# A change to a kernel

A Trainium2 kernel in raw Bass. Each change is traced through the code before it is run; then its result is given, and at the end why.

## The kernel

This version passes the check below. Parts that the changes do not touch are left out, as marked.

~~~python
import numpy as np
import concourse.bass as bass
from concourse import mybir
from contextlib import ExitStack
F32 = mybir.dt.float32
BF16 = mybir.dt.bfloat16
I32 = mybir.dt.int32
ALU = mybir.AluOpType
ACT = mybir.ActivationFunctionType
AX = mybir.AxisListType.X
P = 128
NB, T, D = 8, 256, 512
N = NB * T
NT = N // P
KC = D // P
NH, NG, HD = 8, 4, 64
BLK, NBLK = 16, 257
NPHYS = 16 * NBLK
SEQ = BLK * NBLK
WIN = 256
NJ = 2 * WIN
NC = NJ // P
KW = WIN + P
SB = NJ // BLK + 1
SW = T // BLK + 1
SCALE = 256.0 ** -0.5
RMS_EPS = 1e-6
THETA = 10000.0
NE = 8
NS = 4096
ST = NS // P
NTILE = (2 * N + NE * (P - 1)) // P
PAIRS = (NTILE + 1) // 2
BOTH, LAST = (0, 1), tuple(range(NTILE - 2 * (PAIRS - 1)))
REGION = N + P
ROWS = NE * REGION + NE * P
CELLS = D * D
MW = 3
RANK = 16
BIG = 1e30
NQK = NH + NG
QK = NQK * HD
HEADS = (0, 2, 1, 3, 4, 6, 5, 7)
def words(region, off, dims, dt=F32, parts=P):
    n = int(np.prod(dims))
    a = region[0:parts, off:off + n]
    if dt != F32:
        a = a.bitcast(dt)
    if len(dims) == 1:
        return a
    names = "abcd"[:len(dims)]
    return a.rearrange(f"p ({' '.join(names)}) -> p {' '.join(names)}",
                       **{c: int(d) for c, d in zip(names[1:], dims[1:])})
def program(nc, d):
    ctx = ExitStack()
    with ctx:
        def sb(name, shape, dt=F32):
            return ctx.enter_context(nc.sbuf_tensor(name, shape, dt))
        def sem(name):
            return ctx.enter_context(nc.semaphore(name))
        def sem2(name):
            return [sem(name + "_0"), sem(name + "_1")]
        R1 = sb("R1", [P, 16384])
        R2 = sb("R2", [P, 16384])
        R3 = sb("R3", [P, 8192])
        R4 = sb("R4", [P, 8192])
# ... lines 67 to 104 left out
        mask = words(R2, 8960, [2, KW])
        key_bias = words(R2, 9728, [2, KW])
        o_sb = words(R2, 10496, [D])
        o_t = words(R2, 11008, [KC, P])
        stage = words(R2, 11520, [2048])
        w_o = words(R4, 0, [KC, D])
        w0_t = words(R4, 2048, [KC, D])
        kv = [words(R4, 4096 + 2048 * s, [NC, D]) for s in range(2)]
        m_w = words(R1, 0, [KC, NE, D])
        a_rows = words(R3, 0, [NT, D])
        xs_in = [words(R3, 512 * s, [D]) for s in range(2)]
        xs_t = [words(R3, 1024 + 512 * s, [KC, P]) for s in range(2)]
        h_sb = [words(R3, 2048 + 512 * s, [D]) for s in range(2)]
        h_t = [words(R3, 3072 + 512 * s, [KC, P]) for s in range(2)]
        y_sb = [words(R3, 4096 + 512 * s, [D]) for s in range(2)]
        yb = [words(R3, 5120 + 512 * s, [D]) for s in range(2)]
        fc1 = words(R2, 0, [KC, NE, D])
        fc2 = words(R1, 0, [KC, NE, D])
        b1_bc = words(R4, 0, [NE, D])
        b2_bc = words(R4, 4096, [NE, D])
        x_row = [words(R3, 512 * s, [D]) for s in range(2)]
        y1 = [words(R3, 1024 + 512 * s, [D]) for s in range(2)]
        x1 = [words(R3, 3072 + 512 * s, [D]) for s in range(2)]
        x1_t = [words(R3, 4096 + 512 * s, [KC, P]) for s in range(2)]
        xa_t = [words(R3, 5120 + 128 * s, [P]) for s in range(2)]
        w1_t = words(R3, 5376, [KC, D])
        lora_a = words(R3, 7424, [KC, P])
        lora_b = sb("lora_b", [P, D])
        zrow = sb("zrow", [P, D // 2])
        end_i = sb("end_i", [P, NE], I32)
        x2_rows = words(R4, 0, [NT, D])
        ident = sb("ident", [P, P])
        tri = sb("tri", [P, P], BF16)
        ones = sb("ones", [P, P], BF16)
        low = sb("low", [P, P])
        band = sb("band", [P, KW], BF16)
        jrow = sb("jrow", [P, NJ], BF16)
        gate0 = sb("gate0", [P, KC, NE])
        gate1 = sb("gate1", [P, KC, NE])
        wo_g = sb("wo_g", [P, KC, NE])
        w1_g = sb("w1_g", [P, KC, NE])
        b_g = sb("b_g", [P, NE])
        lens_i = sb("lens_i", [P, NB], I32)
        ints = sb("ints", [P, 64], I32)
        lens = sb("lens", [P, NB])
        lo = sb("lo", [P, NB])
        neg_len = sb("neg_len", [P, NB])
        room = sb("room", [P, NB])
        first = sb("first", [P, NB])
        adapt_i = sb("adapt_i", [P, NB], I32)
        scal_bc = sb("scal_bc", [P, NE])
        alpha_bc = sb("alpha_bc", [P, NE])
        part = sb("part", [P, 4])
        iot = sb("iot", [P, 64], I32)
        iof = sb("iof", [P, 64])
        rev = sb("rev", [P, NE])
        sel_b = sb("sel_b", [P, NB])
        gains = sb("gains", [P, 2, HD])
        inv_f = sb("inv_f", [P, HD // 2])
        pos = sb("pos", [P, NT])
        carry = sb("carry", [P, NB])
        off = sb("off", [P, NB])
        blk = sb("blk", [P, NC, NB])
        edge = sb("edge", [P, 2, NB, NB])
        best = sb("best", [P, NC, NB])
        fidx = sb("fidx", [P, NC, NB])
        found = sb("found", [P, NC, NB])
        old_idx = sb("old_idx", [P, 2 * NB], I32)
        new_idx = sb("new_idx", [P, NC * NB], I32)
        ms_i = sb("ms_i", [P, ST], I32)
        ms_f = sb("ms_f", [P, ST])
        cell_i = sb("cell_i", [P, ST], I32)
        cell_j = sb("cell_j", [P, ST], I32)
# ... lines 178 to 217 left out
        ex_i = sb("ex_i", [P, NTILE], I32)
        row_i = sb("row_i", [P, NTILE], I32)
        tile_io = sb("tile_io", [P, NTILE])
        ps = ctx.enter_context(nc.psum_tensor("ps", [P, 8, 512], F32))
        def bank(b, dims=None):
            a = ps[:, b, :]
            if dims is None:
                return a
            n = int(np.prod(dims))
            a = ps[:, b, 0:n]
            if len(dims) == 1:
                return a
            return a.rearrange("p (a b) -> p a b", b=int(dims[-1]))
        S = {}
        for name in ("rope_d p0_dma sparse_d w_qkv raw_dma consts zero_ok eqa eql rope_in rope_r rope_ok idx_ok eaw_in imp_s eaw_ok eaw_p eaw_c "
                     "delta wgt_ok tot_p cell_ok pre_w pre_c zdone r_end zrows mscat "
                     "s_dot s_mx s_exp s_pt s_pe s_pv s_norm mstage m_done att_w q_ld "
                     "r_sel r_slot r_ok l_ex l_mi k_mi l_mt k_mt r_l r_lexp acc_z xs_sc x2_sc x2_sc2 mt_sc mt2_sc w5 b1_d b2_d fc1_d fc2_d c_rt c_rtc outs").split():
            S[name] = sem(name)
        S2 = {}
        for name in ("bk bc ssd rec root p1o p1w kvd kvc "
                     "l_in l_tx l_xt l_mm l_ye l_st k_in k_tx k_xt k_m1 k_hb k_hg k_th k_ht k_m2 k_ye k_yb k_st "
                     "c_in c_x1 c_tx c_xt c_xa c_xe c_h c_x2 c_g c_lg c_st").split():
            S2[name] = sem2(name)
        S4 = {name: [sem(f"{name}_{i}") for i in range(4)] for name in ("x_in", "qkv", "a1", "p1p")}
        def wait(eng, semaphore, value):
            if not isinstance(value, int) or value > 0:
                eng.wait_ge(semaphore, value)
        ORDER = (("o1", 0), ("a1", 1), ("g1", 0), ("q0", 0), ("q1", 1), ("k0", 0), ("k1", 1), ("rt", 1),
                 ("o0", 0), ("a0", 1), ("g0", 0))
        KINDS = {"first": ("q0", "q1", "k0", "k1", "o0", "a0", "g0"),
                 "mid": tuple(x for x, _ in ORDER),
                 "last": ("o1", "a1", "g1", "rt", "o0", "a0", "g0"),
                 "after": ("o1", "a1", "g1", "rt")}
        def uses(B, kind):
            base = {"first": (2, 2), "mid": (6 * B, 5 * B), "last": (6 * B, 5 * B), "after": (6 * NB - 2, 5 * NB - 2)}[kind]
            n, out = [0, 0], {}
            for x, bk in ORDER:
                if x in KINDS[kind]:
                    out[x] = (bk, base[bk] + n[bk])
                    n[bk] += 1
            return out
        def periods(eng, period):
            period(0, "first", 0, 0)
            with eng.Fori(0, NB // 2 - 1) as i:
                period(2 * i + 1, "mid", 1, i)
                period(2 * i + 2, "mid", 0, i)
            period(NB - 1, "last", 1, 0)
        block = ctx.enter_context(nc.Block())
        @block.sync
        def _(sp):
# ... lines 269 to 292 left out
            def load_x(t, s):
                sp.dma_start(xt[s], xt_v[:, :, t, :]).then_inc(S4["x_in"][s], 16)
            def store_qkv(t, s):
                sp.dma_start(np_v[:, t, :], qkv_out[s][:, D:2 * D]).then_inc(S2["p1w"][s], 16)
                sp.dma_start(qn_v[:, t, :], qkv_out[s][:, 0:D]).then_inc(S2["p1w"][s], 16)
            sp.wait_ge(S["zero_ok"], 1)
            mb = d["m_buf"][0:CELLS, :].rearrange("(p a) e -> p (a e)", p=P)
            for i in range(8):
                sp.dma_start(mb[:, 2048 * i:2048 * (i + 1)], zero).then_inc(S["zdone"], 16)
            sp.dma_start(d["m_buf"][CELLS:CELLS + P, :], zero[:, 0:NE]).then_inc(S["zdone"], 16)
            for x in range(2):
                sp.dma_start(d[f"meta{x}"].rearrange("(p a) n -> p (a n)", p=P), zero[:, 0:ROWS // P * MW]
                             ).then_inc(S["zdone"], 16)
            sp.dma_start(d["xs"][NE * REGION:ROWS, :].rearrange("(p a) n -> p a n", p=P),
                         zero[:, 0:D].unsqueeze(1).broadcast_to([P, NE, D])).then_inc(S["zdone"], 16)
            with sp.Fori(0, NT // 4 - 1) as i:
                for s in range(4):
# ... lines 310 to 332 left out
            def zero_ends(n):
                sp.wait_ge(S["r_end"], n)
                for e in range(NE):
                    end = sp.value_load(end_i[0:1, e:e + 1], min_val=0, max_val=ROWS - P * NE)
                    sp.dma_start(d["xs"][bass.ds(end, P), :].rearrange("p (h n) -> p h n", h=2),
                                 zrow[:].unsqueeze(1).broadcast_to([P, 2, D // 2])).then_inc(S["zrows"], 16)
                sp.wait_ge(S["zrows"], 16 * NE * n)
            def expert_io(meta_d, load, read, meta_sent, meta_load, meta_read):
                def fetch(row, s):
                    sp.dma_start(xs_in[s], d["xs"][bass.ds(row, P), :]).then_inc(load[s], 16)
                def fetch_meta(row, s):
                    sp.dma_start(meta_in[:, s, :], meta_d[bass.ds(row, P), :]).then_inc(meta_load, 16)
                def rows_of(t, slots=BOTH):
                    return [sp.value_load(row_i[0:1, bass.ds(t + s, 1)], min_val=0, max_val=ROWS - P) for s in slots]
                def following(i, slots):
                    rows = rows_of(2 * i + 2, slots)
                    for s in slots:
                        sp.wait_ge(read[s], i + 1)
                        fetch(rows[s], s)
                    sp.wait_ge(meta_read, i + 1)
                    for s in slots:
                        fetch_meta(rows[s], s)
# ... lines 355 to 373 left out
            def load_sums(t, s):
                sp.dma_start(x_row[s], acc_v[0][:, t, :]).then_inc(S2["c_in"][s], 16)
                sp.dma_start(y1[s], acc_v[1][:, t, :]).then_inc(S2["c_in"][s], 16)
# ... lines 377 to 380 left out
            def x_io(c0, c1):
                with sp.Fori(c0, c1) as i:
                    for s in range(2):
                        sp.wait_ge(S2["c_x1"][s], i + 1)
                        load_sums(2 * i + 2 + s, s)
                        sp.dma_start(out_v[:, 2 * i + s, :], x1[s]).then_inc(S2["c_st"][s], 16)
# ... lines 387 to 401 left out
        def _(po):
# ... lines 403 to 433 left out
            def old_rows(b):
                for c in range(2):
                    col = c * NB + b
                    po.indirect_dma_start(out=kv[b % 2][:, c, :], out_offset=None, in_=d["kv_pool"],
                                          in_offset=bass.IndirectOffsetOnAxis(ap=old_idx[:, col:col + 1], axis=0)
                                          ).then_inc(S2["kvc"][b % 2], 16)
            def new_rows(b):
                for c in (2, 3):
                    col = c * NB + b
                    po.indirect_dma_start(out=kv[b % 2][:, c, :], out_offset=None, in_=d["new_kv"],
                                          in_offset=bass.IndirectOffsetOnAxis(ap=new_idx[:, col:col + 1], axis=0)
                                          ).then_inc(S2["kvd"][b % 2], 16)
                po.wait_ge(S2["kvc"][b % 2], 32 * (b // 2 + 1))
                for c in range(2):
                    col = c * NB + b
                    po.indirect_dma_start(out=kv[b % 2][:, c, :], out_offset=None, in_=d["new_kv"],
                                          in_offset=bass.IndirectOffsetOnAxis(ap=new_idx[:, col:col + 1], axis=0),
                                          bounds_check=N - 1, oob_is_err=False).then_inc(S2["kvd"][b % 2], 16)
            def scatter(rows, meta_d, b, n, done, meta_done):
                po.wait_ge(S["r_slot"], n)
                for dst, src, signal in ((d["xs"], lambda t, c: rows[:, t, :], done), (meta_d, lambda t, c: meta[:, c, t, :], meta_done)):
                    for t in (2 * b, 2 * b + 1):
                        for c in range(2):
                            po.indirect_dma_start(out=dst,
                                                  out_offset=bass.IndirectOffsetOnAxis(ap=slot_i[:, c, t:t + 1], axis=0),
                                                  in_=src(t, c), in_offset=None).then_inc(signal, 16)
            po.wait_ge(S["idx_ok"], 1)
            po.wait_ge(S["pre_w"], 1)
            for b in range(2):
                old_rows(b)
            for s in range(2):
                po.wait_ge(S2["p1w"][s], 32 * (NT // 2))
            for b in range(2):
                new_rows(b)
            po.wait_ge(S["cell_ok"], 1)
            po.wait_ge(S["zdone"], 16 * 12)
            mst = d["m_buf"][0:CELLS, :].rearrange("(k p r) e -> p k (r e)", k=KC, p=P)
            for b in range(NB):
# ... lines 472 to 475 left out
                if b < NB // 2:
                    for t in range(b * ST // 4, (b + 1) * ST // 4):
                        if t:
                            po.wait_ge(S["mscat"], 16 * t)
                        po.indirect_dma_start(out=d["m_buf"],
                                              out_offset=bass.IndirectOffsetOnAxis(ap=cell_i[:, t:t + 1], axis=0),
                                              in_=tot[:, t, :], in_offset=None, compute_op=ALU.add
                                              ).then_inc(S["mscat"], 16)
                if b == NB // 2 - 1:
                    po.wait_ge(S["mscat"], 16 * ST)
                    po.wait_ge(S["att_w"], 32)
                    po.wait_ge(S["tot_p"], 1)
                    po.dma_start(stage, mst[:, KC - 1, 0:2048]).then_inc(S["mstage"], 16)
                if b >= NB // 2:
# ... lines 490 to 505 left out
            def accumulate(sums, made, stored):
                for t in range(NTILE):
                    s = t % 2
                    if t and sums[0] is sums[1]:
                        po.wait_ge(stored[1 - s], 16 * ((t + 1) // 2))
                    elif t > 1:
                        po.wait_ge(stored[s], 16 * (t // 2))
                    po.wait_ge(made[s], t // 2 + 1)
                    po.indirect_dma_start(out=sums[s],
                                          out_offset=bass.IndirectOffsetOnAxis(ap=tok_i[:, s:s + 1], axis=0),
                                          in_=y_sb[s], in_offset=None, bounds_check=N - 1, oob_is_err=False,
                                          compute_op=ALU.add).then_inc(stored[s], 16)
            po.wait_ge(S["acc_z"], 32)
            accumulate((d["acc0"], d["acc1"]), S2["l_ye"], S2["l_st"])
            for b in range(NB):
                if b == NB - 2:
                    po.wait_ge(S["x2_sc"], 16 * NT)
                    po.dma_start(b1_bc, d["b1"].partition_broadcast(P)).then_inc(S["b1_d"], 16)
                for s in range(2):
                    po.wait_ge(S2["c_x2"][s], b + 1)
                scatter(x2_rows, d["meta1"], b, NB + b + 1, S["x2_sc" if b < NB // 2 else "x2_sc2"], S["mt2_sc"])
            for s in range(2):
                po.wait_ge(S2["c_st"][s], 16 * (NT // 2))
            accumulate((d["out"], d["out"]), S2["k_ye"], S2["k_st"])
            for s in range(2):
                po.wait_ge(S2["k_st"][s], 16 * ((NTILE + 1 - s) // 2))
        @block.tensor
        def _(pe):
            def chunks(out, lhs, rhs, first=True, last=True):
                for k in range(KC):
                    m = pe.matmul(out, lhs(k), rhs(k), start=(k == 0 and first), stop=(k == KC - 1 and last))
                return m
            def turn4(out, src):
                for k in range(KC):
                    m = pe.transpose(out[:, k * P:(k + 1) * P], src[:, k * P:(k + 1) * P], ident[:])
                return m
            pe.wait_ge(S["consts"], 1)
            pe.wait_ge(S["raw_dma"], 16 * 5)
            for k in range(KC):
                chunks(ps[:, 7, k * NE:(k + 1) * NE], lambda o: raw_wo[:, o, k * P:(k + 1) * P], lambda o: gate0[:, o, :])
                chunks(ps[:, 7, 64 + k * NE:64 + (k + 1) * NE], lambda o: raw_w1[:, o, k * P:(k + 1) * P],
                       lambda o: gate1[:, o, :])
            chunks(ps[:, 7, 128:128 + NE], lambda o: raw_b[:, o, :], lambda o: gate1[:, o, :]).then_inc(S["pre_w"], 1)
            pe.wait_ge(S["w_qkv"], 16)
            with pe.Fori(0, NT // 4) as i:
                for s in range(4):
                    pe.wait_ge(S4["x_in"][s], 16 * i + 16)
                    pe.wait_ge(S4["p1p"][s], i)
                    if s == 3:
                        pe.wait_ge(S["pre_c"], 1)
                    for h in range(2):
                        m = chunks(ps[:, 2 * s + h, :], lambda k: xt[s][:, k, :], lambda k: wqkv[:, k, h * D:(h + 1) * D])
                    m.then_inc(S4["qkv"][s], 1)
            pe.wait_ge(S["eaw_ok"], 1)
            for s in range(2):
                pe.wait_ge(S4["p1p"][s], NT // 4)
            pe.transpose(ps[0:64, 2, 0:NE], eaw[:], ident[0:NE, 0:NE]).then_inc(S["eaw_p"], 1)
            pe.wait_ge(S["eaw_c"], 1)
            at_v = atoms.rearrange("a (p t) -> a t p", t=ST)
            for t in range(ST):
                m = pe.matmul(ps[:, 2, t * NE:(t + 1) * NE], at_v[:, t, :], eaw_t[:], start=True, stop=True)
            m.then_inc(S["delta"], 1)
            pe.wait_ge(S["wgt_ok"], 1)
            for t in range(ST):
                m = pe.matmul(ps[:, 3, t * NE:(t + 1) * NE], eq_all[:, t, :], wgt[:, t, :], start=True, stop=True)
            m.then_inc(S["tot_p"], 1)
            bk, bc = S2["bk"], S2["bc"]
            def turn_q(s, banks):
                for qt in range(2):
                    b, n = banks[qt]
                    wait(pe, bc[b], n)
                    turn4(ps[:, b, :], q_in[:, qt, :]).then_inc(bk[b], 1)
            def turn_k(s, banks):
                for p in range(2):
                    b, n = banks[p]
                    wait(pe, bc[b], n)
                    for c in range(NC):
                        m = pe.transpose(ps[:, b, c * P:(c + 1) * P], kv[s][:, c, p * P:(p + 1) * P], ident[:])
                    m.then_inc(bk[b], 1)
            def dots(B, u, s):
                qt, h = u // NH, HEADS[u % NH]
                g = h // 2
                base, p, jj = 64 * (g % 2), g // 2, (g // 2) * 2 + h % 2
                wait(pe, S["s_mx"], 16 * B + u - 1)
                pe.matmul(ps[:, 2 + u % 2, 0:KW], q_t[s][base:base + 64, jj, qt * P:(qt + 1) * P],
                          k_t[s][base:base + 64, p, qt * P:qt * P + KW], start=True, stop=True).then_inc(S["s_dot"], 1)
            def turn_p(B, u):
                wait(pe, S["s_exp"], 16 * B + u + 1)
                wait(pe, S["s_pe"], 16 * B + u - 1)
                for c in range(3):
                    m = pe.transpose(ps[:, 4 + u % 2, c * P:(c + 1) * P], prob[u % 4][:, c * P:(c + 1) * P], ident[:])
                m.then_inc(S["s_pt"], 1)
            def mix(B, u, s):
                qt, h = u // NH, HEADS[u % NH]
                wait(pe, S["s_pe"], 16 * B + u + 1)
                if u % NH == 0:
                    wait(pe, S["s_norm"], 2 * B + qt - 1)
                for c in range(3):
                    m = pe.matmul(ps[:, 6 + qt, h * HD:(h + 1) * HD], prob_t[u % 4][:, c * P:(c + 1) * P],
                                  kv[s][:, qt + c, (NG + h // 2) * HD:(NG + h // 2 + 1) * HD], start=(c == 0), stop=(c == 2))
                m.then_inc(S["s_pv"], 1)
            def tail(at, x, norms):
                b, n = at["o" + x]
                wait(pe, S["s_norm"], norms)
                wait(pe, bc[b], n)
                turn4(ps[:, b, :], o_sb).then_inc(bk[b], 1)
            def project(at, x):
                b, n = at["a" + x]
                wait(pe, bc[0], at["o" + x][1] + 1)
                wait(pe, bc[b], n)
                chunks(ps[:, b, :], lambda k: o_t[:, k, :], lambda k: w_o[:, k, :]).then_inc(bk[b], 1)
                b, n = at["g" + x]
                chunks(ps[:, b, 0:NE], lambda k: o_t[:, k, :], lambda k: wo_g[:, k, :]).then_inc(bk[b], 1)
            def count(at, n):
                b, m = at["rt"]
                wait(pe, S["r_sel"], n)
                wait(pe, bc[b], m)
                sel = selb16[:].rearrange("p t e -> p (t e)")
                pe.matmul(ps[:, b, 0:2 * NE], tri[:], sel, start=True, stop=True)
                pe.matmul(ps[:, b, 2 * NE:4 * NE], ones[:], sel, start=True, stop=True).then_inc(bk[b], 1)
# ... lines 626 to 656 left out
            pe.wait_ge(S["att_w"], 32)
            pe.wait_ge(S["cell_ok"], 1)
            periods(pe, period)
            turn_p(NB - 1, 14)
# ... lines 661 to 667 left out
            count(at, NB)
            pe.wait_ge(S["r_ok"], 1)
            pe.wait_ge(S["m_done"], NB)
            def turn_x(load, done, turned, i, s):
                pe.wait_ge(load[s], 16 * i + 16)
                wait(pe, done[s], i)
                turn4(ps[:, s, :], xs_in[s]).then_inc(turned[s], 1)
            def layer0(i, now, after):
                es = [pe.value_load(ex_i[0:1, bass.ds(2 * i + s, 1)], min_val=0, max_val=NE - 1) for s in now]
                for s in now:
                    pe.wait_ge(S2["l_xt"][s], i + 1)
                    wait(pe, S2["l_ye"][s], i)
                    chunks(ps[:, 2 + s, :], lambda k: xs_t[s][:, k, :], lambda k: m_w[:, k, es[s], :]
                           ).then_inc(S2["l_mm"][s], 1)
                    if s in after:
                        turn_x(S2["l_in"], S2["l_xt"], S2["l_tx"], i + 1, s)
# ... lines 684 to 690 left out
            def turn_x1(i, s):
                pe.wait_ge(S2["c_x1"][s], i + 1)
                wait(pe, S2["c_xt"][s], i)
                turn4(ps[:, s, :], x1[s]).then_inc(S2["c_tx"][s], 1)
            def count1(n, more=True):
                wait(pe, S["r_sel"], NB + n)
                wait(pe, S2["c_xe"][1], n + 1 if more else n)
                sel = selb16[:].rearrange("p t e -> p (t e)")
                pe.matmul(ps[:, 3, P:P + 2 * NE], tri[:], sel, start=True, stop=True)
                pe.matmul(ps[:, 3, P + 2 * NE:P + 4 * NE], ones[:], sel, start=True, stop=True).then_inc(S["c_rt"], 1)
            def linear(i, first, more):
                for s in range(2):
                    pe.wait_ge(S2["c_xt"][s], i + 1)
                    wait(pe, S2["c_xe"][s], i)
                    if s == 1 and not first:
                        wait(pe, S["c_rtc"], i - 1)
                    chunks(ps[:, 2 + s, 0:P], lambda k: lora_a[:, k, :], lambda k: x1_t[s][:, k, :]).then_inc(S2["c_xa"][s], 1)
                for s in range(2):
                    wait(pe, S2["c_x2"][s], i)
                    chunks(ps[:, 4 + s, :], lambda k: x1_t[s][:, k, :], lambda k: w1_t[:, k, :], last=False)
                    if s == 1 and not first:
                        count1(i)
                    pe.wait_ge(S2["c_xe"][s], i + 1)
                    pe.matmul(ps[:, 4 + s, :], xa_t[s], lora_b[:], start=False, stop=True).then_inc(S2["c_h"][s], 1)
                    wait(pe, S2["c_lg"][s], i)
                    chunks(ps[:, 6 + s, 0:NE], lambda k: x1_t[s][:, k, :], lambda k: w1_g[:, k, :], last=False)
                    pe.matmul(ps[:, 6 + s, 0:NE], xa_t[s], b_g[:], start=False, stop=True).then_inc(S2["c_g"][s], 1)
                    if more:
                        turn_x1(i + 1, s)
            for s in range(2):
                turn_x1(0, s)
            linear(0, True, True)
            with pe.Fori(1, NT // 2 - 1) as i:
                linear(i, False, True)
            linear(NT // 2 - 1, False, False)
            count1(NT // 2, False)
            pe.wait_ge(S["r_ok"], 2)
            pe.wait_ge(S["fc1_d"], 32 * KC)
            pe.wait_ge(S["fc2_d"], 32 * KC)
            def layer1(i, now, after):
                es = [pe.value_load(ex_i[0:1, bass.ds(2 * i + s, 1)], min_val=0, max_val=NE - 1) for s in now]
                for s in now:
                    pe.wait_ge(S2["k_xt"][s], i + 1)
                    wait(pe, S2["k_hb"][s], i)
                    chunks(ps[:, 2 + s, :], lambda k: xs_t[s][:, k, :], lambda k: fc1[:, k, es[s], :]
                           ).then_inc(S2["k_m1"][s], 1)
                for s in now:
                    pe.wait_ge(S2["k_hg"][s], i + 1)
                    wait(pe, S2["k_ht"][s], i)
                    turn4(ps[:, 4 + s, :], h_sb[s]).then_inc(S2["k_th"][s], 1)
                    if s in after:
                        turn_x(S2["k_in"], S2["k_xt"], S2["k_tx"], i + 1, s)
                for s in now:
                    pe.wait_ge(S2["k_ht"][s], i + 1)
                    wait(pe, S2["k_yb"][s], i)
                    chunks(ps[:, 6 + s, :], lambda k: h_t[s][:, k, :], lambda k: fc2[:, k, es[s], :]
                           ).then_inc(S2["k_m2"][s], 1)
            for s in range(2):
                turn_x(S2["k_in"], S2["k_xt"], S2["k_tx"], 0, s)
            with pe.Fori(0, PAIRS - 2) as i:
                layer1(i, BOTH, BOTH)
            layer1(PAIRS - 2, BOTH, LAST)
            layer1(PAIRS - 1, LAST, ())
        @block.scalar
        def _(ac):
            chunked = "(k p) n -> p k n"
# ... lines 757 to 767 left out
            ac.activation(cos_t.rearrange("p a b -> p (a b)"), ang2.rearrange("p a b -> p (a b)"), ACT.Sin
                          ).then_inc(S["rope_r"], 1)
            ac.wait_ge(S["pre_w"], 1)
            ac.activation(wo_g[:].rearrange("p a b -> p (a b)"), ps[:, 7, 0:KC * NE], ACT.Copy)
            ac.activation(w1_g[:].rearrange("p a b -> p (a b)"), ps[:, 7, 64:64 + KC * NE], ACT.Copy)
            ac.activation(b_g[:], ps[:, 7, 128:128 + NE], ACT.Copy).then_inc(S["pre_c"], 1)
            ac.wait_ge(S["eaw_in"], 1)
            ac.wait_ge(S["sparse_d"], 16 * 3)
# ... lines 776 to 780 left out
            with ac.Fori(0, NT // 4) as i:
                for pair in range(2):
                    for x in range(2):
# ... lines 784 to 790 left out
                        ac.wait_ge(S2["p1w"][x], 64 * i + 32 * pair)
                        ac.activation(qkv_out[x][:, QK:2 * D], ps[:, 2 * s + 1, QK - D:D], ACT.Copy).then_inc(S4["a1"][s], 1)
                    ac.wait_ge(S2["rec"][0], 2 * i + pair + 1)
                    ac.activation(root[:].rearrange(flat), rstd[:].rearrange(flat), ACT.Sqrt).then_inc(S2["root"][0], 1)
            ac.wait_ge(S["eaw_p"], 1)
            ac.activation(eaw_t[:], ps[0:64, 2, 0:NE], ACT.Copy).then_inc(S["eaw_c"], 1)
            bk, bc = S2["bk"], S2["bc"]
            def out_of(use, dst):
                b, n = use
                wait(ac, bk[b], n + 1)
                ac.activation(dst, ps[:, b, :] if len(dst.shape) == 2 else ps[:, b, :].rearrange("p (a b) -> p a b", b=P),
                              ACT.Copy).then_inc(bc[b], 1)
            def expo(B, u):
                wait(ac, S["s_mx"], 16 * B + u + 1)
                wait(ac, S["s_pt"], 16 * B + u - 3)
                ac.activation(prob[u % 4], msk_s[u % 2], ACT.Exp, bias=nmx[:, u:u + 1], scale=SCALE,
                              accum_out=sums[:, u:u + 1]).then_inc(S["s_exp"], 1)
            def evac(B, u):
                wait(ac, S["s_pt"], 16 * B + u + 1)
                wait(ac, S["s_pv"], 16 * B + u - 3)
                ac.activation(prob_t[u % 4], ps[:, 4 + u % 2, 0:KW], ACT.Copy).then_inc(S["s_pe"], 1)
            def period(B, kind, s, i):
                at = uses(B, kind)
# ... lines 814 to 838 left out
            ac.wait_ge(S["m_done"], 2 * KC)
            ac.wait_ge(S["r_ok"], 1)
            fc1_v = d["fc1"].rearrange("e (k p) n -> p k e n", p=P)
            def load_fc(dst, src, m, signal):
                k, e = m // 2, slice(NE // 2 * (m % 2), NE // 2 * (m % 2 + 1))
                ac.dma_start(dst[:, k, e], src[:, k, e]).then_inc(signal, 16)
            def layer0(i, slots=BOTH):
                for s in slots:
                    ac.wait_ge(S2["l_tx"][s], i + 1)
                    wait(ac, S2["l_mm"][s], i)
                    ac.activation(xs_t[s].rearrange(flat), ps[:, s, :], ACT.Copy).then_inc(S2["l_xt"][s], 1)
                ac.wait_ge(S["l_mi"], 32 * i + 16 * len(slots))
                wait(ac, S["l_mt"], i)
                ac.activation(ew[:], meta_in[:, :, 1:3], ACT.Exp).then_inc(S["l_ex"], 1)
# ... lines 853 to 862 left out
            for s in range(2):
                ac.wait_ge(S2["l_st"][s], 16 * ((NTILE + 1 - s) // 2))
            fc2_v = d["fc2"].rearrange("e (k p) n -> p k e n", p=P)
            def turned(i, s):
                ac.wait_ge(S2["c_tx"][s], i + 1)
                wait(ac, S2["c_h"][s], i)
                ac.activation(x1_t[s].rearrange(flat), ps[:, s, :], ACT.Copy).then_inc(S2["c_xt"][s], 1)
            def x2_out(i, s):
                ac.wait_ge(S2["c_h"][s], i + 1)
                ac.activation(junk_a[:, s:s + 1], ident[:, 0:1], ACT.Copy)
                ac.activation(x2_rows[:, 2 * i + s, :], ps[:, 4 + s, :], ACT.Copy).then_inc(S2["c_x2"][s], 1)
            def soft(i):
                ac.wait_ge(S["r_l"], i + 1)
                ac.activation(lg[:].rearrange(flat), lg[:].rearrange(flat), ACT.Exp).then_inc(S["r_lexp"], 1)
            def outs(i, more=True):
                for s in range(2):
                    x2_out(i, s)
                    if more:
                        turned(i + 1, s)
                ac.drain()
            for s in range(2):
                turned(0, s)
            for i in range(KC):
                outs(i)
                load_fc(fc2, fc2_v, 2 * i, S["fc2_d"])
                soft(i)
                load_fc(fc2, fc2_v, 2 * i + 1, S["fc2_d"])
            with ac.Fori(KC, NT // 2 - 1) as i:
                outs(i)
                soft(i)
            outs(NT // 2 - 1, False)
            soft(NT // 2 - 1)
            for s in range(2):
                ac.wait_ge(S2["c_st"][s], 16 * (NT // 2))
            def gelu(i, slots):
                for s in slots:
                    ac.wait_ge(S2["k_hb"][s], i + 1)
                    ac.activation(h_sb[s], h_sb[s], ACT.Gelu).then_inc(S2["k_hg"][s], 1)
            with ac.Fori(0, PAIRS - 1) as i:
                gelu(i, BOTH)
            gelu(PAIRS - 1, LAST)
        @block.vector
        def _(ve):
            TT, TS, CP = ve.tensor_tensor, ve.tensor_scalar, ve.tensor_copy
            def red(out, in_, op=ALU.max):
                return ve.tensor_reduce(out, in_, AX, op)
            ve.wait_ge(S["rope_d"], 16 * 4)
            ve.wait_ge(S["consts"], 1)
            CP(iof[:, 0:33], iot[:, 0:33])
            CP(lens[:], lens_i[:])
            ve.drain()
            CP(part[:, 0:1], iof[:, 32:33])
            ve.drain()
# ... lines 916 to 1108 left out
            def build_mask(B, qt):
                out1, out2 = key_bias[:, 0, :], key_bias[:, 1, :]
                jr = jrow[:, qt * P:qt * P + KW]
                ve.scalar_tensor_tensor(out1, jr, neg_len[:, bass.ds(B, 1)], band[:], ALU.is_lt, ALU.max)
                ve.drain()
                ve.scalar_tensor_tensor(out2, jr, room[:, bass.ds(B, 1)], out1, ALU.is_ge, ALU.max)
                ve.drain()
                TS(mask[:, qt, :], out2, -BIG, None, ALU.mult)
                ve.drain()
            def top(B, u):
                wait(ve, S["s_dot"], 16 * B + u + 1)
                ve.memset(junk[:, 0:1], 0.0)
                if not isinstance(B, int) or 16 * B + u - 1 > 0:
                    wait(ve, S["s_exp"], 16 * B + u - 1)
                    ve.memset(junk[:, 1:2], 0.0)
                ve.tensor_tensor_reduce(out=msk_s[u % 2], in0=ps[:, 2 + u % 2, 0:KW], in1=mask[:, u // NH, :], scale=1.0,
                                        scalar=-3e38, op0=ALU.add, op1=ALU.max, accum_out=mx[:, u:u + 1])
                ve.drain()
                TS(nmx[:, u:u + 1], mx[:, u:u + 1], -SCALE, None, ALU.mult).then_inc(S["s_mx"], 1)
            def norm(B, qt):
                wait(ve, S["s_pv"], 16 * B + 8 * qt + 8)
                ve.reciprocal(rsum[:], sums[:, 8 * qt:8 * qt + 8])
                ve.drain()
                for y in range(2):
                    TT(o_sb.rearrange("p (g y x d) -> p g y x d", g=2, y=2, x=2)[:, :, y],
                       ps[:, 6 + qt, :].rearrange("p (g y x d) -> p g y x d", g=2, y=2, x=2)[:, :, y],
                       rsum[:].rearrange("p (g x y) -> p g x y", g=2, x=2)[:, :, :, y].unsqueeze(3).broadcast_to([P, 2, 2, HD]),
                       ALU.mult)
                ve.drain().then_inc(S["s_norm"], 1)
            def row(at, x, t):
                b, n = at["a" + x]
                wait(ve, bk[b], n + 1)
                ve.memset(junk[:, 2:3], 0.0)
                CP(a_rows[:, t, :], ps[:, b, :]).then_inc(bc[b], 1)
                b, n = at["g" + x]
                wait(ve, bk[b], n + 1)
                TS(lg[:, int(x), :], ps[:, b, 0:NE], 50.0, -50.0, ALU.min, ALU.max).then_inc(bc[b], 1)
            def b3(a):
                return a.unsqueeze(2).broadcast_to([P, 2, NE])
            def rb(a):
                return a.unsqueeze(1).broadcast_to([P, 2, NE])
# ... lines 1150 to 1208 left out
            def place0(at, t):
                b, n = at["rt"]
                wait(ve, bk[b], n + 1)
                ve.memset(junk[:, 3:4], 0.0)
                return place(t, 0, ps[:, b, 0:2 * NE], ps[:, b, 2 * NE:4 * NE], (bc[b], 1))
            def tiles():
                def step(ins):
                    ve.drain()
                    return ins
                ve.drain()
                CP(end_i[:], run[:])
                ve.drain().then_inc(S["r_end"], 1)
                step(TT(ntf[0][:], run[:], region0[:], ALU.subtract))
                step(TS(ntf[0][:], ntf[0][:], float(P - 1), None, ALU.add))
                step(CP(nti[:], ntf[0][:]))
                step(TS(nti[:], nti[:], 7, None, ALU.arith_shift_right))
                CP(ntf[2][:], nti[:])
                step(CP(ntf[0][:], nti[:]))
                u, v = ntf[0], ntf[1]
                for sh in (1, 2, 4):
                    TT(v[:, sh:], u[:, sh:], u[:, :NE - sh], ALU.add)
                    step(CP(v[:, :sh], u[:, :sh]))
                    u, v = v, u
                TS(ntf[3][:], ntf[2][:], -float(P), float(REGION), ALU.mult, ALU.add)
                ve.drain()
                step(TT(ex_c[:], u[:].unsqueeze(1).broadcast_to([P, NTILE, NE]),
                        tile_io[:].unsqueeze(2).broadcast_to([P, NTILE, NE]), ALU.is_le))
                step(red(ex_f[:], ex_c[:, :, 0:NE - 1], ALU.add))
                CP(ex_i[:], ex_f[:])
                step(TT(ex_c[:], ex_c[:], ntf[3][:].unsqueeze(1).broadcast_to([P, NTILE, NE]), ALU.mult))
                step(red(ex_f[:], ex_c[:], ALU.add))
                step(ve.scalar_tensor_tensor(ex_f[:], tile_io[:], float(P), ex_f[:], ALU.mult, ALU.add))
                CP(row_i[:], ex_f[:])
                ve.drain().then_inc(S["r_ok"], 1)
                CP(run[:], region0[:])
# ... lines 1244 to 1290 left out
            def tokens(i, load, slots):
                ve.wait_ge(load, 32 * i + 16 * len(slots))
                TS(tok_f[:], meta_in[:, :, 0], 0.0, float(4 * N), ALU.is_equal, ALU.mult)
                ve.drain()
                ve.scalar_tensor_tensor(tok_f[:], tok_f[:], -1.0, meta_in[:, :, 0], ALU.add, ALU.add)
                ve.drain()
            def layer0(i, slots):
# ... lines 1298 to 1305 left out
                for s in slots:
                    wait(ve, S2["l_st"][s], 16 * i)
                    CP(tok_i[:, s:s + 1], tok_f[:, s:s + 1])
                    ve.wait_ge(S2["l_mm"][s], i + 1)
                    TS(y_sb[s], ps[:, 2 + s, :], w_row[:, s:s + 1], None, ALU.mult).then_inc(S2["l_ye"][s], 1)
                ve.drain()
            with ve.Fori(0, PAIRS - 1) as i:
                layer0(i, BOTH)
            layer0(PAIRS - 1, LAST)
            for s in range(2):
                ve.wait_ge(S2["l_st"][s], 16 * ((NTILE + 1 - s) // 2))
            def make_x1(i, s):
                ve.wait_ge(S2["c_in"][s], 32 * i + 32)
                ve.memset(junk[:, 8 + s:9 + s], 0.0)
                if not isinstance(i, int) or i > 0:
                    ve.wait_ge(S2["c_st"][s], 16 * i)
                    ve.memset(junk[:, 10 + s:11 + s], 0.0)
                    ve.wait_ge(S2["c_tx"][s], i)
                    ve.memset(junk[:, 12 + s:13 + s], 0.0)
                TT(x1[s], x_row[s], y1[s], ALU.add).then_inc(S2["c_x1"][s], 1)
            def place1(i):
                ve.wait_ge(S["c_rt"], i + 1)
                ve.memset(junk[:, 3:4], 0.0)
                return place(2 * i, 1, ps[:, 3, P:P + 2 * NE], ps[:, 3, P + 2 * NE:P + 4 * NE], (S["c_rtc"], 1))
            def linear(i, first, more):
                for s in range(2):
                    ve.wait_ge(S2["c_xa"][s], i + 1)
                    TS(xa_t[s], ps[:, 2 + s, 0:P], sel_b[:, bass.ds(i, 1)], None, ALU.mult).then_inc(S2["c_xe"][s], 1)
                if more:
                    make_x1(i + 1, 0)
                    make_x1(i + 1, 1)
                if not first:
                    for _ in choose(1):
                        pass
                for s in range(2):
                    if s == 1 and not first:
                        for _ in place1(i - 1):
                            pass
                    ve.wait_ge(S2["c_g"][s], i + 1)
                    CP(lg[:, s, :], ps[:, 6 + s, 0:NE]).then_inc(S2["c_lg"][s], 1)
                ve.drain()
                red(rr[:], lg[:])
                ve.drain()
                TT(lg[:], lg[:], b3(rr[:]), ALU.subtract).then_inc(S["r_l"], 1)
                ve.wait_ge(S["r_lexp"], i + 1)
                red(rr[:], lg[:], ALU.add)
                ve.drain()
                ve.reciprocal(rs2[:], rr[:])
                ve.drain()
                TT(lg[:], lg[:], b3(rs2[:]), ALU.mult)
            make_x1(0, 0)
            make_x1(0, 1)
            linear(0, True, True)
            with ve.Fori(1, NT // 2 - 1) as i:
                linear(i, False, True)
            linear(NT // 2 - 1, False, False)
            for _ in choose(1):
                pass
            for _ in place1(NT // 2 - 1):
                pass
            tiles()
            ve.wait_ge(S["b1_d"], 16)
            for s in range(2):
                ve.wait_ge(S2["c_st"][s], 16 * (NT // 2))
            def turned1(i, slots):
                for s in slots:
                    ve.wait_ge(S2["k_tx"][s], i + 1)
                    wait(ve, S2["k_m1"][s], i)
                    CP(xs_t[s].rearrange(flat), ps[:, s, :]).then_inc(S2["k_xt"][s], 1)
            def layer1(i, now, after):
                es = [ve.value_load(ex_i[0:1, bass.ds(2 * i + s, 1)], min_val=0, max_val=NE - 1) for s in now]
                tokens(i, S["k_mi"], now)
                CP(w_row[:], meta_in[:, :, 1]).then_inc(S["k_mt"], 1)
                ve.drain()
                for s in now:
                    ve.wait_ge(S2["k_m1"][s], i + 1)
                    TT(h_sb[s], ps[:, 2 + s, :], b1_bc[:, es[s], :], ALU.add).then_inc(S2["k_hb"][s], 1)
                if isinstance(i, int):
                    ve.wait_ge(S["b2_d"], 16)
                for s in now:
                    ve.wait_ge(S2["k_th"][s], i + 1)
                    wait(ve, S2["k_m2"][s], i)
                    CP(h_t[s].rearrange(flat), ps[:, 4 + s, :]).then_inc(S2["k_ht"][s], 1)
                if after:
                    turned1(i + 1, after)
                for s in now:
                    ve.wait_ge(S2["k_m2"][s], i + 1)
                    TT(yb[s], ps[:, 6 + s, :], b2_bc[:, es[s], :], ALU.add).then_inc(S2["k_yb"][s], 1)
                    ve.drain()
                    wait(ve, S2["k_st"][s], 16 * i)
                    CP(tok_i[:, s:s + 1], tok_f[:, s:s + 1])
                    TS(y_sb[s], yb[s], w_row[:, s:s + 1], None, ALU.mult)
                    ve.drain().then_inc(S2["k_ye"][s], 1)
            turned1(0, BOTH)
            layer1(0, BOTH, BOTH)
            with ve.Fori(1, PAIRS - 2) as i:
                layer1(i, BOTH, BOTH)
            layer1(PAIRS - 2, BOTH, LAST)
            layer1(PAIRS - 1, LAST, ())
def kernel(**inputs):
# ... lines 1406 to 1447 left out
    for name, v in ins.items():
        v = t(v)
        arrays["in_" + name] = v
        d[name] = nc.dram_tensor("in_" + name, v.shape, mybir.dt.from_np(v.dtype), kind="ExternalInput").ap()
    for name, shape in (("new_kv", [N, D]), ("qn", [N, D]), ("m_buf", [CELLS + P, NE]), ("xs", [ROWS, D]),
                        ("meta0", [ROWS, MW]), ("meta1", [ROWS, MW]),
                        ("acc0", [N, D]), ("acc1", [N, D])):
        d[name] = nc.dram_tensor(name, shape, F32, kind="Internal").ap()
    d["out"] = nc.dram_tensor("out_x", [N, D], F32, kind="ExternalOutput").ap()
# ... lines 1457 to 1460 left out
~~~

## The check

Each version is built for the chip and then run in the instruction-level simulator with its race detector on. The run must end, and the outputs must be finite and agree with the reference within bounds. A version can fail by a data race, a semaphore race, a deadlock, NaN or inf, wrong values, a read of memory that it has not written, or a refusal by the build. The simulator fills memory that was never written with NaN and refuses most reads of bytes that still belong to an earlier tile. The race detector takes semaphore waits and drains, with what follows from them, as order. Queue order serves between TensorE's matmuls and transposes, except in the row-tile case below; on another engine it does not order a compute instruction's write after an earlier compute instruction's read, whatever the distance. It also counts as data races, when nothing orders them, two engines on one PSUM bank and 32-partition quadrant, reads included; two matmuls from different row tiles of one tiling mode into one bank and quadrant; and two Pool instructions in which different Q7 cores both read or both write the same 16 partitions, the cores being counted from each operand's start partition. A wait on an engine's compute instruction covers its earlier compute instructions. Most reads of SBUF or PSUM bytes last written under another tensor's name are refused, padding included.

## Change 1, to the kernel above

~~~diff
--- before.py
+++ after.py
@@ -114,13 +114,12 @@
         a_rows = words(R3, 0, [NT, D])
         xs_in = [words(R3, 512 * s, [D]) for s in range(2)]
         xs_t = [words(R3, 1024 + 512 * s, [KC, P]) for s in range(2)]
-        h_sb = [words(R3, 2048 + 512 * s, [D]) for s in range(2)]
-        h_t = [words(R3, 3072 + 512 * s, [KC, P]) for s in range(2)]
-        y_sb = [words(R3, 4096 + 512 * s, [D]) for s in range(2)]
-        yb = [words(R3, 5120 + 512 * s, [D]) for s in range(2)]
+        h_t = [words(R3, 2048 + 512 * s, [KC, P]) for s in range(2)]
+        y_sb = [words(R3, 3072 + 512 * s, [D]) for s in range(2)]
+        fc1_s = [words(R3, 4096 + 2048 * s, [KC, D]) for s in range(2)]
+        yb = [words(R4, 512 * s, [D]) for s in range(2)]
         fc1 = words(R2, 0, [KC, NE, D])
         fc2 = words(R1, 0, [KC, NE, D])
-        b1_bc = words(R4, 0, [NE, D])
         b2_bc = words(R4, 4096, [NE, D])
         x_row = [words(R3, 512 * s, [D]) for s in range(2)]
         y1 = [words(R3, 1024 + 512 * s, [D]) for s in range(2)]
@@ -137,6 +136,7 @@
         tri = sb("tri", [P, P], BF16)
         ones = sb("ones", [P, P], BF16)
         low = sb("low", [P, P])
+        b1_rows = words(low, 0, [P], F32, NE * KC)
         band = sb("band", [P, KW], BF16)
         jrow = sb("jrow", [P, NJ], BF16)
         gate0 = sb("gate0", [P, KC, NE])
@@ -161,7 +161,9 @@
         sel_b = sb("sel_b", [P, NB])
         gains = sb("gains", [P, 2, HD])
         inv_f = sb("inv_f", [P, HD // 2])
+        b1_t = words(inv_f, 0, [NE, KC])
         pos = sb("pos", [P, NT])
+        b1_s = words(pos, 0, [2, KC])
         carry = sb("carry", [P, NB])
         off = sb("off", [P, NB])
         blk = sb("blk", [P, NC, NB])
@@ -230,13 +232,13 @@
             return a.rearrange("p (a b) -> p a b", b=int(dims[-1]))
         S = {}
         for name in ("rope_d p0_dma sparse_d w_qkv raw_dma consts zero_ok eqa eql rope_in rope_r rope_ok idx_ok eaw_in imp_s eaw_ok eaw_p eaw_c "
-                     "delta wgt_ok tot_p cell_ok pre_w pre_c zdone r_end zrows mscat "
+                     "delta wgt_ok tot_p cell_ok pre_w pre_c b1_p zdone r_end zrows mscat "
                      "s_dot s_mx s_exp s_pt s_pe s_pv s_norm mstage m_done att_w q_ld "
                      "r_sel r_slot r_ok l_ex l_mi k_mi l_mt k_mt r_l r_lexp acc_z xs_sc x2_sc x2_sc2 mt_sc mt2_sc w5 b1_d b2_d fc1_d fc2_d c_rt c_rtc outs").split():
             S[name] = sem(name)
         S2 = {}
         for name in ("bk bc ssd rec root p1o p1w kvd kvc "
-                     "l_in l_tx l_xt l_mm l_ye l_st k_in k_tx k_xt k_m1 k_hb k_hg k_th k_ht k_m2 k_ye k_yb k_st "
+                     "l_in l_tx l_xt l_mm l_ye l_st k_in k_tx k_xt k_w k_m1 k_hg k_m2 k_ye k_yb k_st "
                      "c_in c_x1 c_tx c_xt c_xa c_xe c_h c_x2 c_g c_lg c_st").split():
             S2[name] = sem2(name)
         S4 = {name: [sem(f"{name}_{i}") for i in range(4)] for name in ("x_in", "qkv", "a1", "p1p")}
@@ -519,8 +521,7 @@
             accumulate((d["acc0"], d["acc1"]), S2["l_ye"], S2["l_st"])
             for b in range(NB):
                 if b == NB - 2:
-                    po.wait_ge(S["x2_sc"], 16 * NT)
-                    po.dma_start(b1_bc, d["b1"].partition_broadcast(P)).then_inc(S["b1_d"], 16)
+                    po.dma_start(b1_rows, d["b1"].rearrange("(r p) -> r p", p=P)).then_inc(S["b1_d"], 16)
                 for s in range(2):
                     po.wait_ge(S2["c_x2"][s], b + 1)
                 scatter(x2_rows, d["meta1"], b, NB + b + 1, S["x2_sc" if b < NB // 2 else "x2_sc2"], S["mt2_sc"])
@@ -724,6 +725,9 @@
                 linear(i, False, True)
             linear(NT // 2 - 1, False, False)
             count1(NT // 2, False)
+            pe.wait_ge(S["b1_d"], 16)
+            pe.wait_ge(S2["c_x2"][0], NT // 2)
+            pe.transpose(ps[:, 4, 0:NE * KC], b1_rows, ident[0:NE * KC, 0:NE * KC]).then_inc(S["b1_p"], 1)
             pe.wait_ge(S["r_ok"], 2)
             pe.wait_ge(S["fc1_d"], 32 * KC)
             pe.wait_ge(S["fc2_d"], 32 * KC)
@@ -731,17 +735,16 @@
                 es = [pe.value_load(ex_i[0:1, bass.ds(2 * i + s, 1)], min_val=0, max_val=NE - 1) for s in now]
                 for s in now:
                     pe.wait_ge(S2["k_xt"][s], i + 1)
-                    wait(pe, S2["k_hb"][s], i)
-                    chunks(ps[:, 2 + s, :], lambda k: xs_t[s][:, k, :], lambda k: fc1[:, k, es[s], :]
-                           ).then_inc(S2["k_m1"][s], 1)
+                    pe.wait_ge(S2["k_w"][s], i + 1)
+                    wait(pe, S2["k_hg"][s], i)
+                    for c in range(KC):
+                        m = chunks(ps[:, 2 + s, c * P:(c + 1) * P], lambda k: fc1_s[s][:, k, c * P:(c + 1) * P],
+                                   lambda k: xs_t[s][:, k, :])
+                    m.then_inc(S2["k_m1"][s], 1)
+                for s in after:
+                    turn_x(S2["k_in"], S2["k_xt"], S2["k_tx"], i + 1, s)
                 for s in now:
                     pe.wait_ge(S2["k_hg"][s], i + 1)
-                    wait(pe, S2["k_ht"][s], i)
-                    turn4(ps[:, 4 + s, :], h_sb[s]).then_inc(S2["k_th"][s], 1)
-                    if s in after:
-                        turn_x(S2["k_in"], S2["k_xt"], S2["k_tx"], i + 1, s)
-                for s in now:
-                    pe.wait_ge(S2["k_ht"][s], i + 1)
                     wait(pe, S2["k_yb"][s], i)
                     chunks(ps[:, 6 + s, :], lambda k: h_t[s][:, k, :], lambda k: fc2[:, k, es[s], :]
                            ).then_inc(S2["k_m2"][s], 1)
@@ -894,13 +897,30 @@
             soft(NT // 2 - 1)
             for s in range(2):
                 ac.wait_ge(S2["c_st"][s], 16 * (NT // 2))
-            def gelu(i, slots):
-                for s in slots:
-                    ac.wait_ge(S2["k_hb"][s], i + 1)
-                    ac.activation(h_sb[s], h_sb[s], ACT.Gelu).then_inc(S2["k_hg"][s], 1)
-            with ac.Fori(0, PAIRS - 1) as i:
-                gelu(i, BOTH)
-            gelu(PAIRS - 1, LAST)
+            ac.wait_ge(S["b1_p"], 1)
+            ac.activation(b1_t.rearrange(flat), ps[:, 4, 0:NE * KC], ACT.Copy)
+            ac.wait_ge(S["r_ok"], 2)
+            ac.wait_ge(S["fc1_d"], 32 * KC)
+            def weights(i, s):
+                e = ac.value_load(ex_i[0:1, bass.ds(2 * i + s, 1)], min_val=0, max_val=NE - 1)
+                wait(ac, S2["k_m1"][s], i)
+                ac.activation(b1_s[:, s, :], b1_t[:, e, :], ACT.Copy)
+                ac.activation(fc1_s[s], fc1[:, :, e, :], ACT.Copy).then_inc(S2["k_w"][s], 1)
+            def gelu(i, now, after):
+                for s in now:
+                    ac.wait_ge(S2["k_m1"][s], i + 1)
+                    wait(ac, S2["k_m2"][s], i)
+                    for c in range(KC):
+                        g = ac.activation(h_t[s][:, c, :], ps[:, 2 + s, c * P:(c + 1) * P], ACT.Gelu, bias=b1_s[:, s, c:c + 1])
+                    g.then_inc(S2["k_hg"][s], 1)
+                    if s in after:
+                        weights(i + 1, s)
+            for s in range(2):
+                weights(0, s)
+            with ac.Fori(0, PAIRS - 2) as i:
+                gelu(i, BOTH, BOTH)
+            gelu(PAIRS - 2, BOTH, LAST)
+            gelu(PAIRS - 1, LAST, ())
         @block.vector
         def _(ve):
             TT, TS, CP = ve.tensor_tensor, ve.tensor_scalar, ve.tensor_copy
@@ -1364,7 +1384,6 @@
             for _ in place1(NT // 2 - 1):
                 pass
             tiles()
-            ve.wait_ge(S["b1_d"], 16)
             for s in range(2):
                 ve.wait_ge(S2["c_st"][s], 16 * (NT // 2))
             def turned1(i, slots):
@@ -1377,17 +1396,10 @@
                 tokens(i, S["k_mi"], now)
                 CP(w_row[:], meta_in[:, :, 1]).then_inc(S["k_mt"], 1)
                 ve.drain()
-                for s in now:
-                    ve.wait_ge(S2["k_m1"][s], i + 1)
-                    TT(h_sb[s], ps[:, 2 + s, :], b1_bc[:, es[s], :], ALU.add).then_inc(S2["k_hb"][s], 1)
+                if after:
+                    turned1(i + 1, after)
                 if isinstance(i, int):
                     ve.wait_ge(S["b2_d"], 16)
-                for s in now:
-                    ve.wait_ge(S2["k_th"][s], i + 1)
-                    wait(ve, S2["k_m2"][s], i)
-                    CP(h_t[s].rearrange(flat), ps[:, 4 + s, :]).then_inc(S2["k_ht"][s], 1)
-                if after:
-                    turned1(i + 1, after)
                 for s in now:
                     ve.wait_ge(S2["k_m2"][s], i + 1)
                     TT(yb[s], ps[:, 6 + s, :], b2_bc[:, es[s], :], ALU.add).then_inc(S2["k_yb"][s], 1)
~~~

### Trace

1. The diff, hunk by hunk.
 - R3/R4 views: `h_sb` goes; `h_t` moves to R3 2048..3072, `y_sb` to R3 3072..4096; new `fc1_s` at R3 4096..8192; `yb` moves to R4 0..1024; `b1_bc` goes.
 - `b1_rows` on `low` ([32, 128]), `b1_t` on `inv_f` ([P, 8, 4]), `b1_s` on `pos` ([P, 2, 4]).
 - Semaphores: `b1_p` and `k_w` added; `k_hb`, `k_th`, `k_ht` removed.
 - Pool: the wait on `x2_sc` removed; the b1 load now fills `b1_rows`.
 - TensorE: a transpose of b1 into bank 4; fc1 matmuls made transposed in banks 2 and 3; `turn4` of h removed.
 - ScalarE: copies `b1_t`, then `weights` and a new `gelu` with a per-partition bias.
 - VectorE: the `b1_d` wait, the h add and the `h_t` copy removed; `turned1` comes earlier.

2. Is the transposed product right? `chunks(ps[:, 2 + s, c * P:(c + 1) * P], fc1_s..., xs_t...)` has K=128, M=128 hidden columns, N=128 tokens. The output is hidden on partitions and tokens on columns, the layout `h_t[s][:, c, :]` needs. Each chunk is a finished group of four matmuls before the next opens in that bank. A later `start` clears bits and not data, as the Trainium skill states in its PSUM page, so the four column blocks survive.

3. Does the bias index match? Row r of `b1_rows` holds b1 elements 128r to 128r+127, so r = 4e + c. The transpose gives `ps[p, 4e+c]`, and `b1_t[:, e, c]` reads that. The size is 32 words, and `inv_f` has HD // 2 = 32. `b1_s` takes 8 of the 16 words of `pos`. Whether `d["b1"]` is one-dimensional, as "(r p) -> r p" asks, depends on left-out lines of `kernel`. The last reads of `low`, `inv_f` and `pos` are likewise not all printed.

4. Bank 4: can the b1 transpose meet ScalarE's read in `x2_out`? `pe.wait_ge(S2["c_x2"][0], NT // 2)` waits for 8, the last read of bank 4 in that phase. ScalarE's copy waits `b1_p`. Layer 1 no longer uses banks 4 and 5, so the bank is closed by these two waits.

5. Removed `x2_sc` wait: `yb` covers `x2_rows` tiles 0 and 1, which Pool's scatters read. The printed `yb` write follows `k_m2`, hence `k_in`, a load from `d["xs"]`. That load has to follow the scatters into `xs`; the issuing lines of `expert_io` and the calls around it are partly left out. VectorE also waits for `c_st` 128 per slot. No fault can be shown from the printed lines.

6. `fc1_s` at R3 4096..8192 covers `x1_t`, `xa_t`, `w1_t`, `lora_a`. TensorE reads them in `linear`. The b1 transpose follows on the same queue, and ScalarE's `ac.wait_ge(S["b1_p"], 1)` covers those earlier matmuls. `y_sb` at 3072..4096 covers `x1`: after layer 0 VectorE waits all `l_st` before `make_x1`, and before layer 1 it waits all `c_st`. These moves are ordered.

7. Handshakes in layer 1. NTILE = 39, PAIRS = 20, LAST = (0,).
 - Trip 0: `weights(0, s)` makes `k_w[s]` 1; TensorE waits 1, computes, `k_m1` becomes 1; `gelu` waits 1 and makes `k_hg` 1; TensorE's second product waits `k_hg` 1 and makes `k_m2` 1.
 - Trip 9: `weights(10, s)` waits `k_m1` 10, which trip 9 supplied, before overwriting `fc1_s`; `gelu(9)` waits `k_m2` 9 before overwriting `h_t`; TensorE waits `k_hg` 9 before rewriting bank 2 + s.
 - Last: `gelu(18, BOTH, LAST)` calls `weights(19, 0)` only, and `layer1(19, LAST, ())` takes slot 0 only. `turn_x` for i+1 waits `k_xt` i+1, already given, and VectorE's `turned1(i + 1)` waits `k_m1` i+1, given before TensorE needs it. Counts agree and no cycle appears.

8. Same-engine order on ScalarE, first `b1_t`: `ac.activation(b1_t..., ps[:, 4, 0:NE * KC], ACT.Copy)` writes, and after waits on `r_ok` and `fc1_d` the next activation is `ac.activation(b1_s[:, s, :], b1_t[:, e, :], ACT.Copy)`. Does either wait follow from the write of `b1_t`? `r_ok` comes from VectorE's `tiles()` and `fc1_d` from loads issued before. Neither depends on it, and no `drain` stands between. The Trainium skill's VectorE page warns that consecutive operations on one engine can read a just-written value stale, and gives the case of a ScalarE accumulator output used as the next operation's scale. So this read after write has no order.

9. Then `b1_s`. Written by `weights(i, s)`, it is read as `bias=b1_s[:, s, c:c + 1]` in `gelu(i)`. That read is ordered: the `k_w` increment comes on the following activation, TensorE waits it, and ScalarE waits `k_m1`. The other direction is different. At i = 0, s = 0, four Gelu activations read `b1_s[:, 0, 0..3]`; then `weights(1, 0)` runs, and its only wait is `wait(ac, S2["k_m1"][s], i)` with value 1, met before the Gelu activations began. `g.then_inc(S2["k_hg"][s], 1)` is waited on by TensorE, not by ScalarE. The next instruction, `ac.activation(b1_s[:, s, :], ...)`, overwrites the bytes. The check says queue order on this engine does not order a write after an earlier read. `value_load` supplies no semaphore or drain. The write of `b1_s` is therefore unordered against the bias reads, in every trip with a following tile.

10. Could a TensorE round trip close it? The next `k_m1` (value 2) needs `k_hg` 1, but ScalarE has not waited for it when it writes `b1_s`. Nothing closes it. `fc1_s`, written just after, is read by TensorE only and is guarded by `k_m1`.

11. Weighing. The two ScalarE hazards are fixed by program text and arise on every schedule: the `b1_t` write followed by its read in `weights(0, 0)`, met first, and the `b1_s` overwrite after the Gelu bias reads, which the check's own rule names. The unseen shape of b1 leaves a small chance of a build refusal; no other failure was found. The forecast is a data race in SBUF on the bias buffers.

Verdict before the run: it fails with a data race (chance of passing: 6 in 100).

### Result

The version failed with a data race.

~~~text
RaceCondition: Single-core race (core 0)
READ(inv_f) without proper synchronization with prior op WRITE(inv_f) which is Activation instruction #673, but this READ is only synchronized with Activation instructions through #672.
Prior Instruction I-4866 : ACT Activation wait:S[b1_p]>=1 out=[dt.float32@inv_f_set:[[32, 128], [1, 32]]] in=[dt.float32@ps_set+2048:[[4096, 128], [1, 32]], 0, 1, 0] func=ActivationFunctionType.Copy 
Current Instruction I-4884 : ACT Activation out=[dt.float32@pos_set:[[16, 128], [1, 4]]] in=[dt.float32@inv_f_set:R[Activation_tmp_4882][[32, 128], [1, 4]], 0, 1, 0] func=ActivationFunctionType.Copy 
~~~

## Trying a fix

Step 8 found this fault: write #673 is the `b1_t` copy on `inv_f`, and I-4884 in `weights(0, 0)` is ordered only through #672. Step 9's unordered `b1_s` overwrite is the sibling. One drain ahead of that copy in `weights` must supply both orders.

~~~diff
--- before.py
+++ after.py
@@ -905,4 +905,5 @@
                 e = ac.value_load(ex_i[0:1, bass.ds(2 * i + s, 1)], min_val=0, max_val=NE - 1)
                 wait(ac, S2["k_m1"][s], i)
+                ac.drain()
                 ac.activation(b1_s[:, s, :], b1_t[:, e, :], ACT.Copy)
                 ac.activation(fc1_s[s], fc1[:, :, e, :], ACT.Copy).then_inc(S2["k_w"][s], 1)
~~~

The drain finishes the `b1_t` copy before its first reader and the four Gelu bias reads before `b1_s` is overwritten, in the prologue and every loop trip. It changes no count and adds no wait on another engine, so no new cycle. What remains is a fault this one hid, most likely a reuse of `pos`, `low` or R4 that rests on left-out lines. Passing is likelier than not. Chance of passing: 82 in 100.

The patched version passed the check.

The patched version passed the check; it was not run on a chip. The patch cures both hazards and keeps the whole change. The run does not prove step 9's hazard alone. The drain also runs in `weights(0, 1)`, where nothing new needs it. `b1_t` could instead be drained once after its copy, with `b1_s` needing its own drain or a wait that covers the Gelu bias reads.

## Why change 1 failed

The deciding rule comes from the check: waits and drains, with what follows from them, make order. The message applies it to a read after a write on one engine, and the check's text names the write after an earlier read.

Before the change no ScalarE instruction in layer 1 took a bias from a small table. VectorE added `b1_bc` after the wait on `b1_d`, and `k_hb` handed the sum to ScalarE.

Whether a chip would suffer is unclear. The Trainium skill's VectorE page reports stale reads for back-to-back operations, a ScalarE accumulator output among them, but here two semaphore waits and a `value_load` fall between the write and the read, and no run on a chip shows whether the write has landed by then.

The trace in hindsight. The forecast was right. Step 8 decided it and holds: it named the pair in the message and the two waits that do not depend on the write. Recounted: NTILE 39, PAIRS 20, `c_st` 128, 32 words of `b1_t`.

Step 9's second fault was never reported, since the check stopped at the first pair. The patched version keeps `b1_s` and orders its refill by the same drain, so no run shows that fault alone.

Steps 3 and 5 left doubts on omitted lines: the shape of `d["b1"]`, the last uses of `low`, `inv_f` and `pos`, and the order of scatters and loads. The patched version keeps all of these and passed, so they close for this check. Step 8's "loads issued before" for `fc1_d` also rested on lines left out.

To carry over. When an instruction on an engine other than TensorE writes a buffer that a later instruction on the same engine reads, check that a drain, or a wait that follows from the write, stands between; waits on unrelated semaphores do not count. If the buffer is then refilled, check the refill against the earlier reads too.
